# A change to a kernel

A Trainium2 kernel in raw Bass. Each change is traced through the code before it is run; then its result is given, and at the end why.

## The inputs

From the reference program:

~~~python
kernel_name = 'mk_conv_seq_d2_conv_nhwc192_365c93'
~~~

The reference program's inputs, by name, type and shape:

~~~text
x: float32 [4, 32, 32, 192]
L0_conv_n1g: float32 [9, 192]
L0_conv_n1b: float32 [9, 192]
L0_conv_in_w: float32 [9, 192, 768]
L0_conv_conv_w: float32 [9, 384, 1, 3, 3]
L0_conv_conv_b: float32 [9, 384]
L0_conv_xproj_w: float32 [9, 4, 44, 384]
L0_conv_dt_w: float32 [9, 4, 384, 12]
L0_conv_dt_b: float32 [9, 4, 384]
L0_conv_A_logs: float32 [9, 4, 384, 16]
L0_conv_Ds: float32 [9, 4, 384]
L0_conv_ong: float32 [9, 384]
L0_conv_onb: float32 [9, 384]
L0_conv_out_w: float32 [9, 384, 192]
L0_conv_n2g: float32 [9, 192]
L0_conv_n2b: float32 [9, 192]
L0_conv_w1: float32 [9, 192, 768]
L0_conv_b1: float32 [9, 768]
L0_conv_w2: float32 [9, 768, 192]
L0_conv_b2: float32 [9, 192]
L1_conv_x_proj_weight: float32 [4, 44, 192]
L1_conv_dt_projs_weight: float32 [4, 192, 12]
L1_conv_dt_projs_bias: float32 [4, 192]
L1_conv_A_logs: float32 [768, 16]
L1_conv_Ds: float32 [768]
L1_conv_ln_weight: float32 [192]
L1_conv_ln_bias: float32 [192]
~~~

## The kernel

This version passes the check below. Parts that the changes do not touch are left out, as marked.

~~~python
import concourse.bass as bass
from concourse import mybir
from contextlib import ExitStack
BATCH, HH, WW, C = 4, 32, 32, 192
L = HH * WW
DEPTH, DI, NS, R, K, MLP = 9, 384, 16, 12, 4, 768
HALF = 512
TOK = L // 128
# ... lines 9 to 18 stand in the diff
U_DTB, U_AL, U_DS, U_END = 0, 8, 136, 144
class Count:
    def __init__(self, sem, first, per0, per1):
        self.sem, self.first, self.per0, self.per1 = sem, first, per0, per1
def build(nc, x, w_in, w_xp, w_dt, w_out, w_1, w_2, vec, vec96, b2, l_xp, l_dt, l_vec, l_ln, out):
# ... lines 24 to 26 left out
    AX = mybir.AxisListType.X
    ctx = ExitStack()
# ... lines 29 to 35 stand in the diff
        du = sb("du", [128, 3, L])
        db = sb("db", [128, SLOTS, L])
        hc = sb("hc", [128, SLOTS, L])
        sp_e = sb("sp_e", [128, L])
        sp_s = sb("sp_s", [128, L])
# ... lines 41 to 49 stand in the diff
        A = sb("A", [128, 3 * K * NS])
        ds_sum = sb("ds_sum", [128, 3])
        eps = sb("eps", [128, 1])
# ... lines 53 to 55 left out
        wxp = sb("wxp", [128, 3, K, XR])
# ... lines 57 to 60 left out
        vc = sb("vc", [128, V_END])
# ... lines 62 to 65 left out
        mv = sb("mv", [128, TOK, 2])
        sd = sb("sd", [128, TOK])
        rstd = sb("rstd", [128, TOK])
# ... lines 69 to 74 left out
        xt = part(TOK * C).rearrange("p (j c) -> p j c", j=TOK)
        xn = part(TOK * C).rearrange("p (j c) -> p j c", j=TOK)
# ... lines 77 to 79 left out
        yn = part(TOK * DI).rearrange("p (j c) -> p j c", j=TOK)
# ... lines 81 to 83 left out
        hid = flat[:, o - TOK * DI - 3 * L:o - TOK * DI - 3 * L + MT * L].rearrange("p (m t) -> p m t", m=MT)
        assert o <= 2 * NB * L
        ps = ctx.enter_context(nc.psum_tensor("ps", [128, 8, HALF], f32))
# ... lines 87 to 92 stand in the diff
        G0, G1 = K * NH * 3, K * NH * CT
        consts = count("consts")
        w_loaded = count("w_loaded")
# ... lines 96 to 117 stand in the diff
        st_free = count("st_free", 0, K * (1 + 3), K * (1 + CT))
        hi_done = count("hi_done", 0, K, K)
        r1_done = count("r1_done", 0, K, K)
        mid_done = count("mid_done", 0, K, K)
# ... lines 122 to 130 left out
        bc_ready = count("bc_ready", 0, K * 2 * NS, K * 2 * NS)
        exp_done = count("exp_done", 0, S0, S1)
        mul1_done = count("mul1_done", 2, S0, S1)
        scan_done = count("scan_done", SLOTS, S0, S1)
        mul2_done = count("mul2_done", 2, S0, S1)
# ... lines 136 to 141 left out
        out_proj = count("out_proj", 0, 1, 0)
# ... lines 143 to 151 stand in the diff
                self.closing, self.it = closing, it
                self.P, self.T = (PC, CT) if closing else (128, 3)
                self.unit, self.free = UNITS[self.T]
                self.dtb = U_DTB if closing else V_DTB
            def at(self, c, k):
# ... lines 157 to 187 stand in the diff
            steps = K * NS * T
# ... lines 189 to 191 left out
            for s in range(steps):
# ... lines 193 to 200 left out
                if n == 1 and g:
                    h = g - 1
                    evac(h, h // (NH * T), h // T % NH, h % T)
# ... lines 204 to 219 stand in the diff
            with e.Fori(0, DEPTH) as l:
# ... lines 221 to 226 left out
        def weights_there(e, l):
            e.wait_ge(w_loaded.sem, 16 * NW0 * DEPTH + 16 * NW1 if l is None else l * (16 * NW0) + 16 * NW0)
        def in_time(ap, k):
            return ap.rearrange("p (h w) -> p w h", h=HH) if k % 2 else ap.rearrange("p (h w) -> p h w", h=HH)
# ... lines 231 to 236 left out
        def y_taken(I, g):
            n_act = (K * NH - 1) * I.T
            return (y_final, 0) if g == 0 else (y_evac, g) if g <= n_act else (y_final, g - n_act)
# ... lines 240 to 250 stand in the diff
                                     (vc[0:PC, 0:U_END], l_vec),
# ... lines 252 to 258 stand in the diff
                                 (wdt[:, :, :].rearrange("p a b -> p (a b)"), w_dt),
# ... lines 260 to 265 left out
            def image(I, b):
# ... lines 267 to 279 stand in the diff
                e.wait_ge(z_stored.sem, I.at(z_stored, 16))
                e.sem_inc(gate_sp.sem, 1)
                e.wait_ge(summed.sem, I.at(summed, S0))
                e.sem_inc(gate_sp.sem, 1)
                e.wait_ge(mul1_done.sem, I.at(mul1_done, S0))
                e.sem_inc(gate_sp.sem, 1)
                e.dma_start(xt, x_img).then_inc(x_loaded.sem, 16)
                e.dma_start(zb, z_dram.rearrange("p (c t) -> p c t", c=3)).then_inc(z_loaded.sem, 16)
# ... lines 288 to 295 stand in the diff
            e.sem_inc(delta_done.sem, 1)
            e.memset(ident[:, :], 0.0).then_inc(consts.sem, 1)
            e.memset(sel[:, :], 0.0).then_inc(consts.sem, 1)
            e.memset(ones[:, :], 1.0).then_inc(consts.sem, 1)
            e.memset(eps[:, :], LN_EPS).then_inc(consts.sem, 1)
# ... lines 301 to 308 left out
                    .then_inc(consts.sem, 1)
# ... lines 310 to 327 stand in the diff
                def step(g, k, nh, tile, n):
                    s = g * NB + n
                    if n == 0 and nh == 0:
                        e.wait_ge(du_done.sem, I.at(du_done, k * T + tile + 1))
                    if tile == 0:
                        e.wait_ge(bc_ready.sem, I.at(bc_ready, (k * NH + nh) * 2 * NB + 2 * n + 1))
# ... lines 334 to 338 left out
        @block.scalar
# ... lines 340 to 345 stand in the diff
                cl = l is None
                P, n, at = (PC, CT * K * NS, U_AL) if cl else (128, 3 * K * NS, V_AL)
                base = DEPTH * 2 if cl else l * 2
                e.activation(A[0:P, 0:n], vc[0:P, at:at + n], ACT.Exp).then_inc(w_made.sem, 1)
                e.wait_ge(w_made.sem, base + 1)
                e.activation(A[0:P, 0:n], A[0:P, 0:n], ACT.Copy, scale=-1.0).then_inc(w_made.sem, 1)
                e.wait_ge(w_made.sem, base + 2)
# ... lines 353 to 358 stand in the diff
                    ins = e.activation(xnT[:, c, :], bank2(2 * c, PC), ACT.Identity,
                                       scale=vc96[:, g_at + c:g_at + c + 1], bias=vc96[:, b_at + c:b_at + c + 1])
                ins.then_inc(turned_out.sem, 1)
            def image(I, b):
                P, T = I.P, I.T
# ... lines 364 to 374 stand in the diff
                        src = bank2(Y if m % 2 else ST)
                        if m < 3:
                            if m == 0:
                                e.wait_ge(pad_zero.sem, I.at(pad_zero, 1))
                            e.activation(xpad[:, m, 1:HH + 1, 1:WW + 1], src.rearrange("p (h w) -> p h w", h=HH),
# ... lines 380 to 402 stand in the diff
                        bias = vc[0:P, I.dtb + i:I.dtb + i + 1]
                        e.wait_ge(st_full.sem, I.at(st_full, I.unit[("delta", k, tile)] + 1))
                        e.wait_ge(delta_done.sem, I.at(delta_done, i))
                        e.wait_ge(du_done.sem, I.at(du_done, max(i - T + 1, 0)))
                        if k >= 1:
                            e.wait_ge(exp_done.sem, I.at(exp_done, (((k - 1) * NH + 1) * T + tile + 1) * NB))
# ... lines 409 to 420 stand in the diff
                    blk, n, w = k * NH + nh, i // 2, i % 2
                    e.wait_ge(st_full.sem, I.at(st_full, I.unit[("spread", k, nh, i)] + 1))
# ... lines 423 to 434 stand in the diff
                def evac(g, k, nh, tile):
                    if (k, nh) != (K - 1, NH - 1):
                        e.wait_ge(summed.sem, I.at(summed, (g + 1) * NB))
                        e.activation(ysb[0:P, tile, :], bank2(Y, P), ACT.Copy).then_inc(y_evac.sem, 1)
                scans(T, rows, delta_of, spread, step, evac)
# ... lines 440 to 452 stand in the diff
                        .then_inc(gelu_done.sem, 1)
            images(e, layer_start, image)
        @block.vector
        def _(e):
            e.sem_inc(scan_done.sem, SLOTS)
# ... lines 458 to 463 stand in the diff
                P, T, at = (PC, CT, U_DS) if l is None else (128, 3, V_DS)
                e.reduce_sum(ds_sum[0:P, 0:T], vc[0:P, at:at + T * K].rearrange("p (t k) -> p t k", k=K), axis=AX)\
                    .then_inc(ds_made.sem, 1)
                e.wait_ge(ds_made.sem, DEPTH + 1 if l is None else l + 1)
# ... lines 468 to 490 stand in the diff
                            if tap == 0:
# ... lines 492 to 495 left out
                            if tap == 0:
                                e.tensor_scalar(o_, win_, w, None, ALU.mult).then_inc(conv_step.sem, 1)
                            else:
                                e.wait_ge(conv_step.sem, I.at(conv_step, (tap - 1) * 3 + c + 1))
# ... lines 500 to 516 stand in the diff
                            .then_inc(rem_done.sem, 1)
# ... lines 518 to 520 left out
                def step(g, k, nh, tile, n):
# ... lines 522 to 527 left out
                    if tile == 0:
                        e.wait_ge(bc_ready.sem, I.at(bc_ready, (k * NH + nh) * 2 * NB + 2 * n + 2))
# ... lines 530 to 533 left out
                def evac(g, k, nh, tile):
                    if (k, nh) == (K - 1, NH - 1):
                        e.wait_ge(summed.sem, I.at(summed, (g + 1) * NB))
# ... lines 537 to 540 left out
                if I.closing:
                    norm(I, 0, lambda j: ps[:, j, 0:C], lambda j: xt[:, j, :], turned, 2)
                    e.wait_ge(normed.sem, I.at(normed, 1))
                    e.tensor_tensor(out=xn, in0=xt, in1=lnw[:, 0:C].unsqueeze(1).broadcast_to((128, TOK, C)),
                                    op=ALU.mult).then_inc(x_new.sem, 1)
                    e.wait_ge(x_new.sem, I.at(x_new, 1))
# ... lines 547 to 568 stand in the diff
                    for c in range(CT):
                        ins = e.transpose(ps[0:PC, 2 * c + j // 4, 128 * (j % 4):128 * (j % 4) + 128],
                                          src[:, j, PC * c:PC * c + PC], ident[:, :])
                ins.then_inc(turned.sem, 1)
            def image(I, b):
                P, T = I.P, I.T
# ... lines 575 to 584 stand in the diff
                            e.wait_ge(in_evac.sem, I.at(in_evac, m - 1))
                        for half in range(2):
                            for c in range(CT):
                                ins = e.matmul(ps[:, (Y if m % 2 else ST) + half, :],
                                               win[:, c, 128 * m:128 * m + 128],
                                               xnT[:, c, HALF * half:HALF * half + HALF],
# ... lines 591 to 609 stand in the diff
                    who, count_ = I.free[("delta", k, tile)]
                    e.wait_ge(who.sem, I.at(who, count_))
                    for half in range(2):
                        ins = e.matmul(ps[0:P, ST + half, :], wdt[:, k, tile * P:tile * P + P],
                                       dts[:, HALF * half:HALF * half + HALF], start=True, stop=True)
                    ins.then_inc(st_full.sem, 1)
# ... lines 616 to 627 stand in the diff
                    first_block = (k, nh) == (0, 0)
                    if n == 0:
                        who, count_ = y_taken(I, g)
                        e.wait_ge(who.sem, I.at(who, count_))
# ... lines 632 to 636 left out
                    for half in range(2):
                        h_ = in_time(hc[0:P, s % SLOTS, :], k)[:, 16 * half:16 * half + 16, :]
                        ins = e.matmul(ps[0:P, Y + half, :].rearrange("p (a b) -> p a b", a=16),
                                       ident[0:P, 0:P], h_, start=first_block and n == 0, stop=n == NB - 1)
                    ins.then_inc(summed.sem, 1)
                scans(T, rows, delta_of, spread, step, idle, ahead=2)
                e.wait_ge(y_final.sem, I.at(y_final, T))
                for j in range(TOK):
                    for tile in range(T):
                        ins = e.transpose(ps[:, j, P * tile:P * tile + P], ysb[0:P, tile, 128 * j:128 * j + 128],
                                          ident[0:P, 0:P])
# ... lines 648 to 654 stand in the diff
                                          yn[:, j, 128 * tile:128 * tile + 128], ident[:, :])
                ins.then_inc(turned.sem, 1)
                e.wait_ge(gated.sem, I.at(gated, 1))
                for j in range(TOK):
                    for c in range(3):
# ... lines 660 to 666 stand in the diff
                    if m >= 4:
                        e.wait_ge(gelu_done.sem, I.at(gelu_done, m - 3))
                    for half in range(2):
                        for c in range(CT):
                            ins = e.matmul(ps[:, 2 * (m % 4) + half, :], w1[:, c, 128 * m:128 * m + 128],
                                           xnT[:, c, HALF * half:HALF * half + HALF], start=c == 0, stop=c == CT - 1)
                    ins.then_inc(up_proj.sem, 1)
                e.wait_ge(gelu_done.sem, I.at(gelu_done, MT))
                for j in range(TOK):
# ... lines 676 to 678 left out
                    ins = e.matmul(ps[:, j, 0:C], ones[:, :], b2r[:, :], start=False, stop=True)
                ins.then_inc(down_proj.sem, 1)
            def layer_start(l):
                weights_there(e, l)
                e.sem_inc(gate_pe.sem, 1)
            images(e, layer_start, image)
def kernel(**inputs):
# ... lines 686 to 726 left out
    for name, a in named.items():
        a = np.ascontiguousarray(a)
        arrays[name + "_in"] = a
        args.append(nc.dram_tensor(name + "_in", a.shape, mybir.dt.from_np(a.dtype), kind="ExternalInput").ap())
    args.append(nc.dram_tensor("out_dram", (BATCH, HH, WW, C), mybir.dt.float32, kind="ExternalOutput").ap())
# ... lines 732 to 734 left out
~~~

## The check

Each version is built for the chip and then run in the instruction-level simulator with its race detector on. The run must end, and the outputs must be finite and agree with the reference within bounds. A version can fail by a data race, a semaphore race, a deadlock, NaN or inf, wrong values, a read of memory that it has not written, or a refusal by the build. The simulator fills memory that was never written with NaN and refuses most reads of bytes that still belong to an earlier tile. The race detector takes semaphore waits and drains, with what follows from them, as order. Queue order serves between TensorE's matmuls and transposes, except in the row-tile case below; on another engine it does not order a compute instruction's write after an earlier compute instruction's read, whatever the distance. It also counts as data races, when nothing orders them, two engines on one PSUM bank and 32-partition quadrant, reads included; two matmuls from different row tiles of one tiling mode into one bank and quadrant; and two Pool instructions in which different Q7 cores both read or both write the same 16 partitions, the cores being counted from each operand's start partition. A wait on an engine's compute instruction covers its earlier compute instructions. Most reads of SBUF or PSUM bytes last written under another tensor's name are refused, padding included.

## Change 1, to the kernel above

~~~diff
--- before.py
+++ after.py
@@ -9,10 +9,9 @@
 PC, CT = 96, 2
 NB = 8
 NH = NS // NB
-EARLY = NB + 1
+EARLY = NB
 MT = MLP // 128
 SLOTS = 4
-DELTA_AT = (0, 1, 3, NB - 1)
 XR = 2 * NS + R
 LN_EPS = 1e-5
 V_CW, V_CB, V_DTB, V_AL, V_DS, V_OG, V_OB, V_B1, V_END = 0, 27, 30, 42, 234, 246, 249, 252, 258
@@ -29,7 +28,7 @@
     with ctx:
         def sb(name, shape, dt=f32):
             return ctx.enter_context(nc.sbuf_tensor(name, shape, dt))
-        x_dram = nc.dram_tensor("x_between", (BATCH, L, C), f32, kind="Internal").ap()
+        x_dram = nc.dram_tensor("x_between", (2 * BATCH, L, C), f32, kind="Internal").ap()
         z_dram = nc.dram_tensor("z_parked", (128, 3 * L), f32, kind="Internal").ap()
         bc = sb("bc", [128, 2, NB, L])
         delta = sb("delta", [128, 3, L])
@@ -41,9 +40,10 @@
         sp_l = sb("sp_l", [128, L])
         xc = sb("xc", [128, 3, L])
         ysb = sb("ysb", [128, 3, L])
+        x_next = sb("x_next", [128, TOK, C])
         bcr = sb("bcr", [64, L])
         dts = sb("dts", [R, L])
-        split = sb("split", [96, L], bf16)
+        split = sb("split", [96, 2, L], bf16)
         sel = sb("sel", [96, 32], bf16)
         ident = sb("ident", [128, 128])
         ones = sb("ones", [1, 128])
@@ -87,6 +87,8 @@
         def bank2(b, p=128):
             return ps[0:p, b:b + 2, :].rearrange("p a b -> p (a b)")
         Y, ST = 4, 6
+        def staging(k, nh, i):
+            return (ST, 0, 2)[i % 3] if (k, nh) == (0, 0) and i < EARLY else ST
         def count(name, first=0, per0=0, per1=0):
             return Count(ctx.enter_context(nc.semaphore(name)), first, per0, per1)
         S0, S1 = K * NS * 3, K * NS * CT
@@ -96,22 +98,24 @@
         w_made = count("w_made")
         gate_pe = count("gate_pe")
         gate_dve = count("gate_dve")
+        gate_act = count("gate_act")
         gate_sp = count("gate_sp")
         gate_pool = count("gate_pool")
         ds_made = count("ds_made")
-        x_loaded = count("x_loaded", 0, 32, 16)
-        stats = count("stats", 0, 24, 8)
-        stats6 = count("stats6", 0, 24, 8)
-        sd_done = count("sd_done", 0, 3, 1)
-        rstd_done = count("rstd_done", 0, 3, 1)
-        normed = count("normed", 0, 3, 1)
+        x_loaded = count("x_loaded", 0, 16, 16)
+        next_loaded = count("next_loaded", 16, 16, 0)
+        stats = count("stats", 8, 24, 8)
+        stats6 = count("stats6", 8, 24, 8)
+        sd_done = count("sd_done", 1, 3, 1)
+        rstd_done = count("rstd_done", 1, 3, 1)
+        normed = count("normed", 1, 3, 1)
         turned = count("turned", 0, 4, 2)
         turned_out = count("turned_out", 0, 2, 0)
         pad_zero = count("pad_zero", 0, 1, 0)
         in_proj = count("in_proj", 0, 6, 0)
         in_evac = count("in_evac", 0, 6, 0)
         conv_step = count("conv_step", 0, 27, 0)
-        xc_ready = count("xc_ready", 0, 1, 1)
+        xc_ready = count("xc_ready", 0, 3, CT)
         z_stored = count("z_stored", 0, 16, 0)
         z_loaded = count("z_loaded", 0, 16, 0)
         st_full = count("st_full", 0, K * (1 + 3 + 2 * NS), K * (1 + CT + 2 * NS))
@@ -143,9 +147,9 @@
         x_mid = count("x_mid", 0, 1, 0)
         up_proj = count("up_proj", 0, MT, 0)
         gelu_done = count("gelu_done", 0, MT, 0)
-        down_proj = count("down_proj", 0, 1, 0)
-        x_new = count("x_new", 0, 1, 2)
-        x_stored = count("x_stored", 16, 16, 16)
+        down_proj = count("down_proj", 1, 1, 0)
+        x_new = count("x_new", 1, 1, 2)
+        x_stored = count("x_stored", 16, 32, 16)
         NW0, NW1 = 9, 4
         class Image:
             def __init__(self, closing, it):
@@ -157,31 +161,45 @@
                 if self.closing:
                     return self.it * c.per1 + (c.first + DEPTH * BATCH * c.per0 + k)
                 return self.it * c.per0 + (c.first + k)
+        SPREAD_3 = ((0,), (1,), (2,), (3,), (4,), (5,), (6, 7), ())
+        SPREAD_2 = ((0,), (1,), (2,), (3,), (4, 5), (6, 7), (), ())
+        def planned(*items):
+            plan = {}
+            for what, at in items:
+                for p, *stages in at:
+                    plan.setdefault(p, []).append((*what, stages))
+            return plan
+        LAST = ((("delta", 2), ((31, 0), (32, 1), (33, 2), (34, 3), (35, 4), (39, 5))),
+                (("next rows",), ((35, 0), (36, 1), (37, 2), (38, 3), (39, 4), (40, 5), (41, 6))))
+        PLAN_3 = planned((("delta", 0), ((9, 0), (10, 1), (11, 2), (12, 3), (13, 4), (17, 5))),
+                         (("delta", 1), ((20, 0), (21, 1), (22, 2), (23, 3), (24, 4), (28, 5))), *LAST)
+        FIRST_3 = planned((("delta", 1), ((24, 0), (25, 1), (26, 2, 3), (27, 4), (31, 5))), *LAST)
+        PLAN_2 = planned((("rows",), ((6, 0, 1, 3, 4), (7, 5, 6))),
+                         (("delta", 0), ((8, 0, 1), (9, 2, 3), (11, 4), (15, 5))),
+                         (("delta", 1), ((16, 0, 1), (17, 2, 3), (19, 4), (23, 5))))
         def side_work(T, s):
             g, n = s // NB, s % NB
             k, nh, tile = g // (NH * T), g // T % NH, g % T
             nk, nn = (k, 1) if nh == 0 else (k + 1, 0)
+            d, p = divmod(s + NB * T, NH * NB * T)
             found = []
             if tile == 0:
-                at_n = {1: (0,), 2: (1,), 3: (2, 3), 4: (4, 5), 5: (6,)}.get(n, ())
+                at_n = (SPREAD_3 if T == 3 else SPREAD_2)[n]
                 found += [("spread", k, nh, EARLY + i) for i in at_n]
-            if nh == 0 and tile + 1 < T and n in DELTA_AT:
-                found.append(("delta", k, tile + 1, DELTA_AT.index(n)))
-            if nh == 1 and k + 1 < K:
-                if T == 3 and tile == 1 and n % 2 == 0:
-                    found.append(("rows", k + 1, n // 2))
-                if T == 2 and tile == 0 and n >= NB - 2:
-                    found += [("rows", k + 1, 2 * (n - NB + 2)), ("rows", k + 1, 2 * (n - NB + 2) + 1)]
-                if tile == T - 1 and n in DELTA_AT:
-                    found.append(("delta", k + 1, 0, DELTA_AT.index(n)))
+            plan = (FIRST_3 if d == 0 else PLAN_3) if T == 3 else PLAN_2
+            for what, *rest, stages in plan.get(p, ()):
+                if what == "next rows" and d + 1 < K:
+                    found += [("rows", d + 1, stage) for stage in stages]
+                elif what != "next rows" and d < K:
+                    found += [(what, d, *rest, stage) for stage in stages]
             if tile == T - 1 and nk < K:
-                found += [("spread", nk, nn, n)] + [("spread", nk, nn, EARLY - 1)] * (n == NB - 1)
+                found.append(("spread", nk, nn, n))
             return found
         def scans(T, rows, delta_of, spread, step, evac, ahead=0):
             do = {"rows": rows, "delta": delta_of, "spread": spread}
-            for stage in range(4):
+            for stage in [*range(T), 3, 4, 5, 6]:
                 rows(0, stage)
-            for stage in range(4):
+            for stage in range(6):
                 delta_of(0, 0, stage)
             for i in range(EARLY):
                 spread(0, 0, i)
@@ -204,16 +222,16 @@
             evac(g, K - 1, NH - 1, T - 1)
         def count_units(T):
             number, free, counts = {}, {}, {st_free: 0, bc_ready: 0}
-            def unit(name, reader):
-                if number:
-                    free[name] = (before[0], counts[before[0]])
+            def unit(name, reader, banks=ST):
+                if banks in before:
+                    free[name] = before[banks]
                 number[name] = len(number)
-                before[0] = reader
                 counts[reader] += 1
-            before = [None]
+                before[banks] = (reader, counts[reader])
+            before = {}
             scans(T, lambda k, stage: stage or unit(("rows", k), st_free),
                   lambda k, tile, stage: stage or unit(("delta", k, tile), st_free),
-                  lambda k, nh, i: unit(("spread", k, nh, i), bc_ready), lambda *a: None, lambda *a: None)
+                  lambda k, nh, i: unit(("spread", k, nh, i), bc_ready, staging(k, nh, i)), lambda *a: None, lambda *a: None)
             return number, free
         UNITS = {3: count_units(3), CT: count_units(CT)}
         def images(e, layer_start, image):
@@ -240,11 +258,13 @@
         block = ctx.enter_context(nc.Block())
         @block.sync
         def _(e):
-            e.dma_start(x_dram.rearrange("b t c -> (b t) c"), x.rearrange("b h w c -> (b h w) c"))\
+            e.dma_start(x_dram[0:BATCH, :, :].rearrange("b t c -> (b t) c"), x.rearrange("b h w c -> (b h w) c"))\
                 .then_inc(x_stored.sem, 16)
+            e.dma_start(x_next[:, :, :], x[0:1, :, :, :].rearrange("o h w c -> (o h w) c")
+                        .rearrange("(j p) c -> p j c", p=128)).then_inc(next_loaded.sem, 16)
             def layer_start(l):
                 if l is None:
-                    e.wait_ge(x_stored.sem, 16 + 16 * DEPTH * BATCH)
+                    e.wait_ge(x_stored.sem, 16 + 32 * DEPTH * BATCH)
                     e.sem_inc(gate_sp.sem, 1)
                     for dst, src in ((wxp[0:PC, 0:CT, :, :].rearrange("p a b c -> p (a b c)"), l_xp),
                                      (wdt[:, :, 0:C], l_dt.rearrange("r (k d) -> r k d", k=K)),
@@ -252,7 +272,7 @@
                                      (lnw[:, :], l_ln.broadcast_to((128, 2 * C)))):
                         e.dma_start(dst, src).then_inc(w_loaded.sem, 16)
                     return
-                e.wait_ge(x_stored.sem, l * (16 * BATCH) + 16)
+                e.wait_ge(x_stored.sem, l * (32 * BATCH) + 16)
                 e.sem_inc(gate_sp.sem, 1)
                 for dst, src in ((win[:, :, :].rearrange("p a b -> p (a b)"), w_in),
                                  (wxp[:, :, :, :].rearrange("p a b c -> p (a b c)"), w_xp),
@@ -267,13 +287,17 @@
                 x_img = x_dram[bass.ds(b, 1), :, :].rearrange("o (j p) c -> p (o j) c", p=128)
                 e.wait_ge(x_stored.sem, I.at(x_stored, 0))
                 e.sem_inc(gate_sp.sem, 1)
-                e.dma_start(xt, x_img).then_inc(x_loaded.sem, 16)
                 if I.closing:
+                    e.dma_start(xt, x_img).then_inc(x_loaded.sem, 16)
                     e.wait_ge(x_new.sem, I.at(x_new, 2))
                     e.sem_inc(gate_sp.sem, 1)
                     e.dma_start(out[bass.ds(b, 1), :, :, :].rearrange("o h w c -> (o h w) c")
                                 .rearrange("(j p) c -> p j c", p=128), xn).then_inc(x_stored.sem, 16)
                     return
+                e.wait_ge(turned.sem, I.at(turned, 1))
+                e.sem_inc(gate_sp.sem, 1)
+                e.dma_start(x_next[:, :, :], x_dram[bass.ds(b + 1, 1), :, :].rearrange("o (j p) c -> p (o j) c", p=128))\
+                    .then_inc(next_loaded.sem, 16)
                 e.wait_ge(in_evac.sem, I.at(in_evac, 6))
                 e.sem_inc(gate_sp.sem, 1)
                 e.dma_start(z_dram.rearrange("p (c t) -> p c t", c=3), zb).then_inc(z_stored.sem, 16)
@@ -288,8 +312,10 @@
                 e.wait_ge(x_new.sem, I.at(x_new, 1))
                 e.sem_inc(gate_sp.sem, 1)
                 e.dma_start(x_img, xt).then_inc(x_stored.sem, 16)
+                e.dma_start(x_dram[bass.ds(b + BATCH, 1), :, :].rearrange("o (j p) c -> p (o j) c", p=128), xt)\
+                    .then_inc(x_stored.sem, 16)
             images(e, layer_start, image)
-            e.wait_ge(x_stored.sem, 16 + 16 * DEPTH * BATCH + 16 * BATCH)
+            e.wait_ge(x_stored.sem, 16 + 32 * DEPTH * BATCH + 16 * BATCH)
         @block.gpsimd
         def _(e):
             e.sem_inc(mul1_done.sem, 2)
@@ -310,18 +336,18 @@
             def image(I, b):
                 P, T = I.P, I.T
                 if not I.closing:
-                    e.wait_ge(x_stored.sem, I.at(x_stored, 0))
+                    e.wait_ge(down_proj.sem, I.at(down_proj, 0))
                     e.sem_inc(gate_pool.sem, 1)
                     e.memset(xpad, 0.0).then_inc(pad_zero.sem, 1)
                 def delta_of(k, tile, stage):
                     i, d = k * T + tile, delta[0:P, tile, :]
-                    if stage == 3:
+                    if stage == 5:
                         e.wait_ge(rem_done.sem, I.at(rem_done, i + 1))
                         e.wait_ge(sum_done.sem, I.at(sum_done, i + 1))
                         e.tensor_tensor(out=d, in0=sp_l[0:P, :], in1=sp_e[0:P, :], op=ALU.subtract)\
                             .then_inc(delta_done.sem, 1)
                         if i == 0:
-                            e.wait_ge(xc_ready.sem, I.at(xc_ready, 1))
+                            e.wait_ge(xc_ready.sem, I.at(xc_ready, T))
                         e.wait_ge(delta_done.sem, I.at(delta_done, i + 1))
                         e.tensor_tensor(out=rows_of(du[0:P, tile, :]), in0=rows_of(d),
                                         in1=in_time(xc[0:P, tile, :], k), op=ALU.mult).then_inc(du_done.sem, 1)
@@ -340,6 +366,7 @@
         def _(e):
             e.sem_inc(y_evac.sem, 1)
             e.wait_ge(consts.sem, 9)
+            e.preload_act_table_set("natural_log_exp_and_others")
             e.activation(ln_one[:, :], one[:, :], ACT.Ln).then_inc(consts.sem, 1)
             def layer_start(l):
                 weights_there(e, l)
@@ -353,6 +380,8 @@
             def root(I, r):
                 e.wait_ge(stats.sem, I.at(stats, 8 * (r + 1)))
                 e.activation(sd[:, :], mv[:, :, 1], ACT.Sqrt, bias=eps[:, 0:1]).then_inc(sd_done.sem, 1)
+            e.wait_ge(stats.sem, TOK)
+            e.activation(sd[:, :], mv[:, :, 1], ACT.Sqrt, bias=eps[:, 0:1]).then_inc(sd_done.sem, 1)
             def turned_norm(I, n_turned, g_at, b_at, count):
                 e.wait_ge(turned.sem, I.at(turned, n_turned))
                 for c in range(CT):
@@ -364,11 +393,9 @@
                 if I.closing:
                     e.wait_ge(turned.sem, I.at(turned, 1))
                     for c in range(CT):
-                        ins = e.activation(xc[0:PC, c, :], bank2(2 * c, PC), ACT.Copy)
-                    ins.then_inc(xc_ready.sem, 1)
-                    e.wait_ge(xc_ready.sem, I.at(xc_ready, 1))
+                        e.activation(xc[0:PC, c, :], bank2(2 * c, PC), ACT.Copy).then_inc(xc_ready.sem, 1)
+                    e.wait_ge(xc_ready.sem, I.at(xc_ready, CT))
                 else:
-                    root(I, 0)
                     turned_norm(I, 1, 0, 2, 1)
                     for m in range(6):
                         e.wait_ge(in_proj.sem, I.at(in_proj, m + 1))
@@ -380,23 +407,26 @@
                                          ACT.Copy).then_inc(in_evac.sem, 1)
                         else:
                             e.activation(zb[:, m - 3, :], src, ACT.Silu).then_inc(in_evac.sem, 1)
-                    e.wait_ge(conv_step.sem, I.at(conv_step, 27))
                     for c in range(3):
-                        ins = e.activation(xc[:, c, :], xc[:, c, :], ACT.Silu, bias=vc[:, V_CB + c:V_CB + c + 1])
-                    ins.then_inc(xc_ready.sem, 1)
+                        e.wait_ge(conv_step.sem, I.at(conv_step, 25 + c))
+                        e.activation(xc[:, c, :], xc[:, c, :], ACT.Silu, bias=vc[:, V_CB + c:V_CB + c + 1])\
+                            .then_inc(xc_ready.sem, 1)
                     e.wait_ge(z_stored.sem, I.at(z_stored, 16))
-                    e.wait_ge(xc_ready.sem, I.at(xc_ready, 1))
+                    e.wait_ge(x_stored.sem, I.at(x_stored, 0))
+                    e.wait_ge(xc_ready.sem, I.at(xc_ready, 3))
+                e.sem_inc(gate_act.sem, 1)
+                e.preload_act_table_set("natural_log_exp_and_others")
                 def rows(k, stage):
-                    if stage == 0:
+                    if stage == 3:
                         e.wait_ge(st_full.sem, I.at(st_full, I.unit[("rows", k)] + 1))
                         e.wait_ge(lo_done.sem, I.at(lo_done, k))
                         e.activation(bcr[0:32, :], bank2(ST, 32), ACT.Copy)
-                        e.activation(split[0:32, :], bank2(ST, 32), ACT.Copy).then_inc(hi_done.sem, 1)
+                        e.activation(split[0:32, k % 2, :], bank2(ST, 32), ACT.Copy).then_inc(hi_done.sem, 1)
                         e.activation(dts[:, :], ps[32:32 + R, ST:ST + 2, :].rearrange("p a b -> p (a b)"),
                                      ACT.Copy).then_inc(st_free.sem, 1)
-                    if stage == 2:
+                    if stage == 5:
                         e.wait_ge(r1_done.sem, I.at(r1_done, k + 1))
-                        e.activation(split[32:64, :], bcr[32:64, :], ACT.Copy).then_inc(mid_done.sem, 1)
+                        e.activation(split[32:64, k % 2, :], bcr[32:64, :], ACT.Copy).then_inc(mid_done.sem, 1)
                 def delta_of(k, tile, stage):
                     i = k * T + tile
                     if stage == 0:
@@ -409,12 +439,14 @@
                         e.activation(sp_e[0:P, :], bank2(ST, P), ACT.Abs, bias=bias).then_inc(abs_done.sem, 1)
                         e.activation(delta[0:P, tile, :], bank2(ST, P), ACT.Relu, bias=bias)\
                             .then_inc(st_free.sem, 1)
+                    if stage == 1:
                         e.wait_ge(abs_done.sem, I.at(abs_done, i + 1))
                         e.activation(sp_e[0:P, :], sp_e[0:P, :], ACT.Exp, scale=-1.0).then_inc(e_done.sem, 1)
-                    if stage == 1:
+                    if stage == 2:
                         e.wait_ge(e_done.sem, I.at(e_done, i + 1))
                         e.activation(sp_s[0:P, :], sp_e[0:P, :], ACT.Identity, bias=one[0:P, 0:1])\
                             .then_inc(s_done.sem, 1)
+                    if stage == 3:
                         e.wait_ge(s_done.sem, I.at(s_done, i + 1))
                         e.activation(sp_l[0:P, :], sp_s[0:P, :], ACT.Ln).then_inc(ln_done.sem, 1)
                 def spread(k, nh, i):
@@ -423,12 +455,14 @@
                     used = 0 if blk == 0 else (blk * T - 1) * NB + n + 1
                     reader = mul2_done if w else mul1_done
                     e.wait_ge(reader.sem, I.at(reader, used))
-                    e.activation(bc[0:P, w, n, :], bank2(ST, P), ACT.Copy).then_inc(bc_ready.sem, 1)
+                    e.activation(bc[0:P, w, n, :], bank2(staging(k, nh, i), P), ACT.Copy).then_inc(bc_ready.sem, 1)
                 def step(g, k, nh, tile, n):
                     s = g * NB + n
                     if n == 0 and nh == 0:
                         e.wait_ge(delta_done.sem, I.at(delta_done, k * T + tile + 1))
                     col = (tile * K + k) * NS + nh * NB + n
+                    if s < 2:
+                        e.wait_ge(bc_ready.sem, I.at(bc_ready, EARLY))
                     e.wait_ge(mul2_done.sem, I.at(mul2_done, s - 1))
                     e.activation(bank2(2 * (s % 2), P), delta[0:P, tile, :], ACT.Exp,
                                  scale=A[0:P, col:col + 1]).then_inc(exp_done.sem, 1)
@@ -440,13 +474,14 @@
                 if I.closing:
                     root(I, 0)
                     return
-                root(I, 1)
+                root(I, 0)
                 e.wait_ge(turned.sem, I.at(turned, 3))
                 for c in range(3):
                     e.activation(gt[:, c, :], bank2(2 * c), ACT.Identity, scale=vc[:, V_OG + c:V_OG + c + 1],
                                  bias=vc[:, V_OB + c:V_OB + c + 1]).then_inc(scaled.sem, 1)
+                root(I, 1)
+                turned_norm(I, 4, 4, 6, 2)
                 root(I, 2)
-                turned_norm(I, 4, 4, 6, 2)
                 for m in range(MT):
                     e.wait_ge(up_proj.sem, I.at(up_proj, m + 1))
                     e.activation(hid[:, m, :], bank2(2 * (m % 4)), ACT.Gelu, bias=vc[:, V_B1 + m:V_B1 + m + 1])\
@@ -458,6 +493,7 @@
             e.sem_inc(mul2_done.sem, 2)
             e.sem_inc(lo_done.sem, 1)
             e.sem_inc(y_final.sem, 1)
+            e.sem_inc(x_new.sem, 1)
             e.wait_ge(consts.sem, 10)
             def layer_start(l):
                 weights_there(e, l)
@@ -468,23 +504,38 @@
                 e.sem_inc(gate_dve.sem, 1)
             def norm(I, r, src, dst, given, n_given):
                 e.wait_ge(given.sem, I.at(given, n_given))
+                stats_of(src)
+                e.wait_ge(stats6.sem, I.at(stats6, 8 * r + 8))
+                moments()
+                e.wait_ge(sd_done.sem, I.at(sd_done, r + 1))
+                e.reciprocal(rstd[:, :], sd[:, :]).then_inc(rstd_done.sem, 1)
+                e.wait_ge(rstd_done.sem, I.at(rstd_done, r + 1))
+                to_norm(src, dst)
+            def stats_of(src):
                 for j in range(TOK):
                     e.bn_stats(st6[:, j, :], src(j)).then_inc(stats6.sem, 1)
-                e.wait_ge(stats6.sem, I.at(stats6, 8 * r + 8))
+            def moments():
                 e.sem_inc(gate_dve.sem, 1)
                 for j in range(TOK):
                     e.bn_aggr(mv[:, j, :], st6[:, j, :]).then_inc(stats.sem, 1)
-                e.wait_ge(sd_done.sem, I.at(sd_done, r + 1))
-                e.reciprocal(rstd[:, :], sd[:, :]).then_inc(rstd_done.sem, 1)
-                e.wait_ge(rstd_done.sem, I.at(rstd_done, r + 1))
+            def to_norm(src, dst):
                 for j in range(TOK):
                     ins = e.tensor_scalar(dst(j), src(j), mv[:, j, 0:1], rstd[:, j:j + 1],
                                           ALU.subtract, ALU.mult)
                 ins.then_inc(normed.sem, 1)
+            def next_tile(j):
+                return x_next[:, j, :]
+            e.wait_ge(next_loaded.sem, 16)
+            stats_of(next_tile)
+            e.wait_ge(stats6.sem, TOK)
+            moments()
+            e.wait_ge(sd_done.sem, 1)
+            e.reciprocal(rstd[:, :], sd[:, :]).then_inc(rstd_done.sem, 1)
+            e.wait_ge(rstd_done.sem, 1)
+            to_norm(next_tile, next_tile)
             def image(I, b):
                 P, T = I.P, I.T
                 if not I.closing:
-                    norm(I, 0, lambda j: xt[:, j, :], lambda j: xn[:, j, :], x_loaded, 16)
                     for tap in range(9):
                         dy, dx = tap // 3, tap % 3
                         for c in range(3):
@@ -500,17 +551,17 @@
                                 e.scalar_tensor_tensor(out=o_, in0=win_, scalar=w, in1=o_, op0=ALU.mult,
                                                        op1=ALU.add).then_inc(conv_step.sem, 1)
                 def rows(k, stage):
-                    if stage == 1:
+                    if stage == 4:
                         e.wait_ge(hi_done.sem, I.at(hi_done, k + 1))
-                        e.tensor_tensor(out=bcr[32:64, :], in0=bcr[0:32, :], in1=split[0:32, :],
+                        e.tensor_tensor(out=bcr[32:64, :], in0=bcr[0:32, :], in1=split[0:32, k % 2, :],
                                         op=ALU.subtract).then_inc(r1_done.sem, 1)
-                    if stage == 3:
+                    if stage == 6:
                         e.wait_ge(mid_done.sem, I.at(mid_done, k + 1))
-                        e.tensor_tensor(out=split[64:96, :], in0=bcr[32:64, :], in1=split[32:64, :],
+                        e.tensor_tensor(out=split[64:96, k % 2, :], in0=bcr[32:64, :], in1=split[32:64, k % 2, :],
                                         op=ALU.subtract).then_inc(lo_done.sem, 1)
                 def delta_of(k, tile, stage):
                     i, d = k * T + tile, delta[0:P, tile, :]
-                    if stage == 2:
+                    if stage == 4:
                         e.wait_ge(s_done.sem, I.at(s_done, i + 1))
                         e.scalar_tensor_tensor(out=sp_e[0:P, :], in0=sp_s[0:P, :], scalar=-1.0,
                                                in1=sp_e[0:P, :], op0=ALU.add, op1=ALU.subtract)\
@@ -547,22 +598,24 @@
                     e.tensor_tensor(out=xn, in0=xn, in1=lnw[:, C:2 * C].unsqueeze(1).broadcast_to((128, TOK, C)),
                                     op=ALU.add).then_inc(x_new.sem, 1)
                     return
-                norm(I, 1, lambda j: ps[:, j, 0:DI], lambda j: yn[:, j, :], turned, 2)
+                norm(I, 0, lambda j: ps[:, j, 0:DI], lambda j: yn[:, j, :], turned, 2)
                 e.wait_ge(z_loaded.sem, I.at(z_loaded, 16))
                 for c in range(3):
                     e.wait_ge(scaled.sem, I.at(scaled, c + 1))
                     ins = e.tensor_tensor(out=gt[:, c, :], in0=gt[:, c, :], in1=zb[:, c, :], op=ALU.mult)
                 ins.then_inc(gated.sem, 1)
                 e.wait_ge(out_proj.sem, I.at(out_proj, 1))
-                e.wait_ge(x_loaded.sem, I.at(x_loaded, 32))
+                e.wait_ge(x_loaded.sem, I.at(x_loaded, 16))
                 e.tensor_tensor(out=xt, in0=ps[:, :, 0:C], in1=xt, op=ALU.add).then_inc(x_mid.sem, 1)
-                norm(I, 2, lambda j: xt[:, j, :], lambda j: xn[:, j, :], x_mid, 1)
+                norm(I, 1, lambda j: xt[:, j, :], lambda j: xn[:, j, :], x_mid, 1)
+                norm(I, 2, next_tile, next_tile, next_loaded, 16)
                 e.wait_ge(down_proj.sem, I.at(down_proj, 1))
                 e.tensor_tensor(out=xt, in0=ps[:, :, 0:C], in1=xt, op=ALU.add).then_inc(x_new.sem, 1)
             images(e, layer_start, image)
         @block.tensor
         def _(e):
             e.sem_inc(summed.sem, SLOTS)
+            e.sem_inc(down_proj.sem, 1)
             e.wait_ge(consts.sem, 9)
             def turn_tokens(src):
                 for j in range(TOK):
@@ -575,10 +628,11 @@
                 if I.closing:
                     e.wait_ge(x_loaded.sem, I.at(x_loaded, 16))
                     turn_tokens(xt)
-                    e.wait_ge(xc_ready.sem, I.at(xc_ready, 1))
+                    e.wait_ge(xc_ready.sem, I.at(xc_ready, CT))
                 else:
-                    e.wait_ge(normed.sem, I.at(normed, 1))
-                    turn_tokens(xn)
+                    e.wait_ge(normed.sem, I.at(normed, 0))
+                    e.wait_ge(x_new.sem, I.at(x_new, 0))
+                    turn_tokens(x_next)
                     e.wait_ge(turned_out.sem, I.at(turned_out, 1))
                     for m in range(6):
                         if m >= 2:
@@ -591,19 +645,20 @@
                                                start=c == 0, stop=c == CT - 1)
                         ins.then_inc(in_proj.sem, 1)
                     e.wait_ge(in_evac.sem, I.at(in_evac, 6))
-                    e.wait_ge(xc_ready.sem, I.at(xc_ready, 1))
                 def rows(k, stage):
-                    if stage:
+                    if stage >= T:
                         return
-                    if ("rows", k) in I.free:
+                    if stage == 0 and ("rows", k) in I.free:
                         who, count_ = I.free[("rows", k)]
                         e.wait_ge(who.sem, I.at(who, count_))
+                    if k == 0:
+                        e.wait_ge(xc_ready.sem, I.at(xc_ready, stage + 1))
                     for half in range(2):
-                        for tile in range(T):
-                            u_ = in_time(xc[0:P, tile, :], k)[:, 16 * half:16 * half + 16, :]
-                            ins = e.matmul(ps[0:XR, ST + half, :].rearrange("p (a b) -> p a b", a=16),
-                                           wxp[0:P, tile, k, :], u_, start=tile == 0, stop=tile == T - 1)
-                    ins.then_inc(st_full.sem, 1)
+                        u_ = in_time(xc[0:P, stage, :], k)[:, 16 * half:16 * half + 16, :]
+                        ins = e.matmul(ps[0:XR, ST + half, :].rearrange("p (a b) -> p a b", a=16),
+                                       wxp[0:P, stage, k, :], u_, start=stage == 0, stop=stage == T - 1)
+                    if stage == T - 1:
+                        ins.then_inc(st_full.sem, 1)
                 def delta_of(k, tile, stage):
                     if stage:
                         return
@@ -616,12 +671,13 @@
                 def spread(k, nh, i):
                     if (nh, i) == (0, 0):
                         e.wait_ge(lo_done.sem, I.at(lo_done, k + 1))
-                    who, count_ = I.free[("spread", k, nh, i)]
-                    e.wait_ge(who.sem, I.at(who, count_))
+                    if ("spread", k, nh, i) in I.free:
+                        who, count_ = I.free[("spread", k, nh, i)]
+                        e.wait_ge(who.sem, I.at(who, count_))
                     row = (i % 2) * NS + nh * NB + i // 2
                     for half in range(2):
-                        ins = e.matmul(ps[0:P, ST + half, :], sel[:, row:row + 1].broadcast_to((96, P)),
-                                       split[:, HALF * half:HALF * half + HALF], start=True, stop=True)
+                        ins = e.matmul(ps[0:P, staging(k, nh, i) + half, :], sel[:, row:row + 1].broadcast_to((96, P)),
+                                       split[:, k % 2, HALF * half:HALF * half + HALF], start=True, stop=True)
                     ins.then_inc(st_full.sem, 1)
                 def step(g, k, nh, tile, n):
                     s = g * NB + n
@@ -648,7 +704,7 @@
                 ins.then_inc(turned.sem, 1)
                 if I.closing:
                     return
-                e.wait_ge(normed.sem, I.at(normed, 2))
+                e.wait_ge(normed.sem, I.at(normed, 1))
                 for tile in range(3):
                     for j in range(TOK):
                         ins = e.transpose(ps[:, 2 * tile + j // 4, 128 * (j % 4):128 * (j % 4) + 128],
@@ -660,7 +716,7 @@
                         ins = e.matmul(ps[:, j, 0:C], gt[:, c, 128 * j:128 * j + 128], wout[:, c, :],
                                        start=c == 0, stop=c == 2)
                 ins.then_inc(out_proj.sem, 1)
-                e.wait_ge(normed.sem, I.at(normed, 3))
+                e.wait_ge(normed.sem, I.at(normed, 2))
                 turn_tokens(xn)
                 e.wait_ge(turned_out.sem, I.at(turned_out, 2))
                 for m in range(MT):
~~~

### Trace

1. Hunks in order.
- `EARLY` 9 → 8; `DELTA_AT` removed.
- `x_dram` doubled; new `x_next` [128, 8, 192]; `split` gains a `k % 2` axis.
- `staging`: early spreads use banks 6, 0, 2 in turn.
- Counts: `gate_act`, `next_loaded` new; `x_loaded` 16 per image; norm counts start one norm ahead; `xc_ready` per tile; `down_proj`, `x_new` first 1; `x_stored` 32 per image.
- `side_work` runs from plans; rows have 7 stages, delta 6.
- `count_units` tracks readers per bank pair.
- Sync: preload of `x_next`, load of image b+1, second store to b+4.
- Pool: the memset waits on `down_proj`.
- Scalar: table preloads, opening Sqrt, per-tile Silu, new `x_stored` and `bc_ready` waits, roots renumbered.
- Vector: opening norm, `norm(I, 2, next_tile, ...)`.
- Tensor: turns `x_next`, rows split by stage, waits renumbered.

2. Space. `x_next` adds 8·192·4 = 6144 bytes and `split` 2048 bytes per partition. Lines 53 to 74 are left out, so no total can be formed.

3. Counts. `stats` first 8, `sd_done`, `rstd_done`, `normed` first 1 match the opening norm. Image 0: `normed` at 0 = 1 is the opening norm, at 1 = 2 the `yn` norm, at 2 = 3 the `xn` norm; image 1 at 0 = 4, norm 2 of image 0. `next_loaded` at 16 = 32 for image 0: preload plus one load. The next load waits on `turned` at 1 of the next image, which follows `normed` at 0, so one load is in flight. `x_stored`: two stores share it, but every printed wait is on a full total, 16 + 32·it; the next stores come after sync's own wait. These agree.

4. `x_dram` reads. For b = 3 the load reads slot 4, written by image 0 of the same layer, the input of the next layer. Sync's `e.wait_ge(x_stored.sem, I.at(x_stored, 0))` covers that store. Slot 4 is rewritten at the end of the next image, after `x_new`, which follows norm 2's wait on `next_loaded`. Ordered both ways.

5. `x_next`. The load waits on `turned` at 1, after the transposes that read it, which followed `normed` at 0. The norm in place waits on `next_loaded`. In norm 2, `st6`, `mv`: `stats6` wait, then `bn_aggr` overwrites `mv` read by norm 1's `tensor_scalar`; the wait on a later DVE instruction covers those. `sd` is rewritten after `stats`, which follows the earlier `rstd_done` wait. Clean.

6. PSUM at image start. `turn_tokens(x_next)` writes banks 0 to 3 after `x_new` at 0, the DVE read of `ps[:, :, 0:C]`. `root(I, 2)` waits `stats` 32, which DVE produces after `normed` at 2 without needing PE; no cycle.

7. Pool memset. It now waits on `down_proj` at 0, the last read of `hid`. Does `xpad` overlap `xt`, still read by the add and the stores? The line that places `xpad` is left out. The first printed `bc` write is behind ScalarE's new `x_stored` wait and `gate_act`.

8. Early spreads. i = 0..7 use banks 6, 0, 2, 6, 0, 2, 6, 0. i = 0 waits on delta's `st_free`; i = 1, 2 have no entry; i = 3 waits `bc_ready` 1, i = 4 waits 2, the last readers of those banks. Banks 0 to 3 were last read by `turned_norm` (PE waited `turned_out`) or by the closing copies (PE waited `xc_ready` CT). Steps 0 and 1 write banks 0 and 2 after `bc_ready` at 8. Step 0 needs `bc_ready` 1 and 2, step 3 needs 8; step 4 needs i = 8, 9, issued at n = 0, 1. With `SPREAD_3`, step 7 needs i = 15, issued at n = 6; `SPREAD_2` issues it at n = 5. The order of side work and step (lines 193 to 200) is left out.

9. Plan positions, T = 3: d, p = divmod(s + 24, 48). p 0..23 is nh = 1 of k = d−1, p 24..47 is nh = 0 of k = d. Delta (d,0) at p 9 waits for exp of tile 0 of the second half, done at p 7, first used p 24. Delta (d,1) at p 20 waits to p 15, used p 32. Delta (d,2) at p 31 waits to p 23, finishes p 39, used p 40. Delta stages never interleave: 17 < 20, 28 < 31, and in `FIRST_3` stage 5 of tile 1 precedes stage 0 of tile 2 at p 31. T = 2 repeats the old positions. No deadlock shows.

10. The rows accumulation on ST. Stages 0, 1, 2 sit at p 35, 36, 37, tile 1 of nh = 0. Spreads occur only on tile 0 and tile 2 (p 24..30, 40..47); delta (d,2) uses ST at p 31. No other matmul writes banks 6, 7 between the `start` and the `stop`, so the hazard of a cleared group that the Trainium skill, PSUM — Partial Sum Buffer, describes does not arise. The copy at p 38 frees ST before the spread at p 40. For T = 2, p 6 holds stages 0, 1, 3 after the spreads ended at n = 5.

11. `split`. Rows for d+1 at p 38..41 write `k % 2` of the other parity while spreads of k = d read theirs. That parity was last read by spreads of d−1, up to p 6, before the rows matmul whose `st_full` ScalarE waits on. PE's wait on `lo_done` at k+1 comes at p 40 of the next cycle for nh = 0? Spread (k+1, 0, 0) is at tile 2 of nh = 1, p 16, after rows finished at p 41. Closed.

12. `dts` is single. `e.activation(dts[:, :], ...)` for d+1 runs at p 38; its last reader for d is the delta (d,2) matmul at p 31, earlier on PE than the rows matmul, so `st_full` covers it. Delta (d+1,0) at p 9 reads the new `dts`: its free entry is the spread at p 6, a later ScalarE instruction than the copy. `bcr` waits `lo_done` at k. Both hold.

13. `xc`. PE's rows stage waits `xc_ready` stage+1; each Silu waits `conv_step` 25+c, the last tap of tile c (tap 8: 24+c+1). Pool waits for T. Right.

14. `preload_act_table_set` is new; the Trainium skill, ScalarE: Activation LUTs, names this set, and does not say how the builder takes the call. The first `rows` stage on ScalarE follows it with its own waits.

15. Closing images. `xt` is loaded after `x_stored` at 0; PE's chain through `x_loaded` covers the last `x_new`. The last extra load and norm of `x_next` read slot 4, written and finite.

16. Weighing. No printed line gives a fault. The open places are the unseen total of step 2 and the unseen `xpad` placement of step 7. The riskiest new access is the exp write to banks 0 and 2 beside the early spreads, closed by `e.wait_ge(bc_ready.sem, I.at(bc_ready, EARLY))`. The version is expected to pass.

Verdict before the run: it passes the check (chance of passing: 62 in 100).

### Result

The version passed the check.

## Why change 1 passed

A near version failed with a data race:

~~~text
RaceCondition: Single-core race (core 0)
WRITE(ps) without proper synchronization with prior op READ(ps) which is Activation instruction #32, but this WRITE is only synchronized with Activation instructions through #30.
Prior Instruction I-2284 : ACT Activation wait:S[mul2_done]>=R[Activation_tmp_2246] out=[dt.float32@bc_set+11264:[[16384, 128], [1, 1024]]] in=[dt.float32@ps_set:[[4096, 128], [1, 1024]], 0, 1, 0] func=ActivationFunctionType.Copy  update:S[bc_ready]++1
[cut]
~~~

From that version to this one (the hunks that bear on the fault; 9 others are left out):

~~~diff
--- before.py
+++ after.py
@@ -10,8 +10,7 @@
 NB = 8
 NH = NS // NB
-EARLY = NB + 1
+EARLY = NB
 MT = MLP // 128
 SLOTS = 4
-DELTA_AT = (0, 1, 3, NB - 1)
 XR = 2 * NS + R
 LN_EPS = 1e-5
@@ -445,4 +462,6 @@
                         e.wait_ge(delta_done.sem, I.at(delta_done, k * T + tile + 1))
                     col = (tile * K + k) * NS + nh * NB + n
+                    if s < 2:
+                        e.wait_ge(bc_ready.sem, I.at(bc_ready, EARLY))
                     e.wait_ge(mul2_done.sem, I.at(mul2_done, s - 1))
                     e.activation(bank2(2 * (s % 2), P), delta[0:P, tile, :], ACT.Exp,
~~~

The fragile place is banks 0 to 3, which gain a use as staging for spreads. `staging` returns `(ST, 0, 2)[i % 3]` for the early spreads, so ScalarE's copies into `bc` read bank 0 (i = 1, 4, 7) and bank 2 (i = 2, 5). Steps 0 and 1 then write `bank2(2 * (s % 2), P)` on the same engine. The check's rule decides the case: off TensorE, queue order does not order a compute instruction's write after an earlier compute instruction's read. The line that holds it is `if s < 2: e.wait_ge(bc_ready.sem, I.at(bc_ready, EARLY))`; the count 8 is the copy of i = 7.

The near version, by its message, already copies a spread out of bank 0, but it lacks this wait. Its message names I-2284, which writes `bc_set+11264`. That is 11·1024, so w = 1, n = 3, i = 7, read from `ps` offset 0. The writer is cut from the message; the next write of bank 0 in the printed code is the Exp of step 0, and the added wait stands before it. With `EARLY = NB + 1` and the same `staging`, which the printed hunks do not show, ScalarE's last `st_full` wait was for i = 8 on bank 2, whose matmul waited for the copy of i = 5. That matches "through #30" against #32.

In the kernel before the change, spreads used only `ST`, so these copies never read banks 0 to 3. The chip was not run.

The trace in hindsight. Step 8 decided it, and step 16 named the closing wait.

Step 3, "every printed wait is on a full total, 16 + 32·it": closing images wait on 1168 + 16·it, still full totals. Step 10, spreads "only ... (p 24..30, 40..47)": they also stand at p 0..6 and 16..23; none falls in p 35..38, so its finding stands.

Step 2's "Lines 53 to 74 are left out" is too wide: lines 56, 61 and 66 to 68 are printed, though the rest still bar a total. Steps 2, 7 and 8 rested on left-out lines (the space total, the `xpad` placement, the order of side work and step), and step 14 on unprinted builder behaviour. The pass settles these for the build and the simulator only.

To carry over. When a change lends a PSUM bank to extra staging, list every later writer of that bank, the reading engine's own instructions included, and every later read of it by another engine, and find a wait or an explicit drain that covers the last new read. Off TensorE, the race detector does not take queue order as ordering a compute instruction's write after an earlier compute instruction's read.
